# A change to a kernel

A Trainium2 kernel in raw Bass. Each change is traced through the code before it is run; then its result is given, and at the end why.

## The inputs

From the reference program:

~~~python
kernel_name = 'mk_decoder_preln_d2_seqx_r4_c01aa3'
~~~

The reference program's inputs, by name, type and shape:

~~~text
x: float32 [4, 1024, 256]
ctx_1024: float32 [4, 77, 256]
L0_attn_W_in: float32 [256, 1024]
L0_attn_conv_w: float32 [512, 4]
L0_attn_conv_b: float32 [512]
L0_attn_W_xproj: float32 [512, 48]
L0_attn_W_dt: float32 [16, 512]
L0_attn_b_dt: float32 [512]
L0_attn_A_log: float32 [512, 16]
L0_attn_D: float32 [512]
L0_attn_W_out: float32 [512, 256]
L0_ffn_router_w: float32 [256, 8]
L0_ffn_router_b: float32 [8]
L0_ffn_expert_w: float32 [8, 256, 256]
L0_ffn_expert_b: float32 [8, 256]
L1_attn_wq: float32 [256, 256]
L1_attn_wk: float32 [256, 256]
L1_attn_wv: float32 [256, 256]
L1_attn_wo: float32 [256, 256]
L1_xattn_Wq: float32 [256, 256]
L1_xattn_bq: float32 [256]
L1_xattn_Wk: float32 [256, 256]
L1_xattn_bk: float32 [256]
L1_xattn_Wv: float32 [256, 256]
L1_xattn_bv: float32 [256]
L1_xattn_Wo: float32 [256, 256]
L1_xattn_bo: float32 [256]
L1_ffn_wg: float32 [8, 256]
L1_ffn_bg: float32 [8]
L1_ffn_Wgate: float32 [8, 1024, 256]
L1_ffn_Wup: float32 [8, 1024, 256]
L1_ffn_Wdown: float32 [8, 256, 1024]
~~~

## The kernel

This version passes the check below. Parts that the changes do not touch are left out, as marked.

~~~python
from contextlib import ExitStack
import concourse.bass as bass
from concourse import mybir
import numpy as np
F32 = mybir.dt.float32
F32R = mybir.dt.float32r
BF16 = mybir.dt.bfloat16
I32 = mybir.dt.int32
U32 = mybir.dt.uint32
ALU = mybir.AluOpType
ACT = mybir.ActivationFunctionType
AX = mybir.AxisListType
P = 128
NB, SEQ, D = 4, 1024, 256
TOK = NB * SEQ
NT = TOK // P
KD = D // P
CH = 512
TC = CH // P
NCH = TOK // CH
# ... lines 21 to 24 left out
ST = 256
NST_TILES = TOP * TOK // ST + 8
def after(eng, sem, i, per, k=None):
    eng.wait_ge(sem, i * per + (per if k is None else k))
def free(eng, sem, i, per, back=2):
    if not isinstance(i, int) or i >= back:
        eng.wait_ge(sem, (i - back + 1) * per)
def n_positive(n):
    return not isinstance(n, int) or n > 0
def chunks(eng, n, mid, front, tail):
    front(0, 0)
    mid(0, 0)
    front(1, 1)
    tail(0, 0)
    with eng.Fori(1, n // 2) as j:
        mid(2 * j - 1, 1)
        front(2 * j, 0)
        tail(2 * j - 1, 1)
        mid(2 * j, 0)
        front(2 * j + 1, 1)
# ... lines 45 to 49 left out
class Kernel:
    def __init__(self, nc, ctx, io):
        self.nc, self.io, self.in_use = nc, io, []
        self.resid = self.sb(ctx, "resid", [P, NT, D])
# ... lines 54 to 63 left out
    def sem(self, ctx, name):
        self.in_use.append(self.nc.alloc_semaphore(name=name))
# ... lines 66 to 70 left out
class LayerNormFront:
    def __init__(self, K, ctx, tag, keep_rows=False):
        nc = K.nc
        self.K, self.nc = K, nc
        sb = lambda n, s, d=F32: K.sb(ctx, f"{tag}_{n}", s, d)
        self.stats = [sb(f"stats{p}", [P, TC, 6]) for p in range(2)]
        self.mv = [sb(f"mv{p}", [P, TC, 2]) for p in range(2)]
        self.veps = [sb(f"veps{p}", [P, TC]) for p in range(2)]
        self.rstd = [sb(f"rstd{p}", [P, TC]) for p in range(2)]
        self.xn = [sb(f"xn{p}", [P, TC, D]) for p in range(2)]
        self.xnT = [sb(f"xnT{p}", [P, KD, CH]) for p in range(2)]
        self.pT = [K.ps(ctx, f"{tag}_pT{k}", [P, CH]) for k in range(KD)]
        sem = lambda n: K.sem(ctx, f"{tag}_{n}")
# ... lines 84 to 89 stand in the diff
        after(eng, self.s_stats, i, TC)
        eng.sem_inc(self.K.held_vector)
        for t in range(TC):
# ... lines 93 to 98 stand in the diff
            nc.vector.tensor_scalar(self.xn[p][:, t, :], R[:, bass.ds(i * TC + t, 1), :].rearrange("p a d -> p (a d)"),
                                    self.mv[p][:, t, 0:1], self.rstd[p][:, t:t + 1],
                                    ALU.subtract, ALU.mult).then_inc(self.s_xn, 1)
    def gpsimd(self, eng, i, p):
        after(eng, self.s_veps, i, 1)
        self.nc.gpsimd.tensor_tensor(self.rstd[p][:, :], self.veps[p][:, :], self.K.minus_half[:, :],
                                     ALU.pow).then_inc(self.s_rstd, 1)
    def tensor(self, eng, i, p):
        after(eng, self.s_xn, i, TC)
        for k in range(KD):
            free(eng, self.s_xnT, i, KD, back=1)
            for t in range(TC):
                last = self.nc.tensor.transpose(self.pT[k][:, t * P:(t + 1) * P],
                                                self.xn[p][:, t, k * P:(k + 1) * P], self.K.ident[:, :])
            last.then_inc(self.s_pT, 1)
    def scalar(self, eng, i, p, s_used=None, per_used=None):
        if s_used is not None:
            free(eng, s_used, i, per_used)
        for k in range(KD):
            after(eng, self.s_pT, i, KD, k + 1)
            self.nc.scalar.copy(self.xnT[p][:, k, :], self.pT[k][:, :]).then_inc(self.s_xnT, 1)
def rows(R, i):
    return R[:, bass.ds(i * TC, TC), :]
def load_and_constants(K):
    nc, io = K.nc, K.io
    with ExitStack() as c:
# ... lines 125 to 127 left out
        def _(eng):
            eng.dma_start(K.resid[:, :, :], io["x"].rearrange("b (t p) d -> p (b t) d", p=P)).then_inc(s_x, 16)
# ... lines 130 to 141 left out
def store(K):
    nc, io = K.nc, K.io
    with ExitStack() as c:
# ... lines 145 to 147 left out
        def _(eng):
            eng.dma_start(io["out"].rearrange("b (t p) d -> p (b t) d", p=P), K.resid[:, :, :]).then_inc(s_out, 16)
            eng.wait_ge(s_out, 16)
def run_for(name, eng, ops):
    for op in ops:
        for who, fn in op:
            if who == name:
                fn(eng)
def interleave(main, other):
    out, done = [], 0
    for n, op in enumerate(main):
        out.append(op)
        upto = (n + 1) * len(other) // len(main)
        out += other[done:upto]
        done = upto
    return out
def mamba(K):
    nc, io, R = K.nc, K.io, K.resid
    DI = io["mb_D"].shape[0]
    ME = DI // P
    NST = io["mb_A_log"].shape[1]
    RANK = io["mb_wdt"].shape[0]
    NPROJ = RANK + 2 * NST
    TAPS = io["mb_conv_w"].shape[1]
    GN = 4
    NGR = NST // GN
    ITEMS = NGR * ME
    LO = 64
    with ExitStack() as c:
        ln = LayerNormFront(K, c, "ml")
        sb = lambda n, s, d=F32: K.sb(c, f"mb_{n}", s, d)
        sem = lambda n: K.sem(c, f"mb_s_{n}")
        w_in = sb("w_in_sb", [P, KD, 2 * DI])
        w_x = sb("w_x_sb", [P, ME, NPROJ])
        w_dt = sb("w_dt_sb", [RANK, DI])
        w_out = sb("w_out_sb", [P, ME, D])
        conv_w, conv_b = sb("conv_w_sb", [P, ME, TAPS]), sb("conv_b_sb", [P, ME])
        b_dt, skip = sb("b_dt_sb", [P, ME]), sb("skip", [P, ME])
# ... lines 186 to 188 left out
        proj = sb("proj", [NPROJ, CH])
        proj_hl = sb("proj_hl", [LO + NPROJ, CH], F32R)
        pick = sb("pick", [LO + NPROJ, 2 * NST])
        spread = sb("spread", [LO + NPROJ, 2 * NST], F32R)
# ... lines 193 to 195 left out
        b_rep = [sb(f"b_rep{q}", [P, GN, CH]) for q in range(2)]
        c_rep = [sb(f"c_rep{q}", [P, GN, CH]) for q in range(2)]
        decay = [sb(f"decay{q}", [P, GN, 1 + CH]) for q in range(2)]
        drive = [sb(f"drive{q}", [P, GN, 1 + CH]) for q in range(2)]
        hc = [sb(f"hc{q}", [P, GN, CH]) for q in range(2)]
# ... lines 201 to 203 left out
        yz = sb("yz", [P, ME, CH])
        pA = [K.ps(c, f"mb_pA{q}", [P, CH]) for q in range(2)]
        pY = [K.ps(c, f"mb_pY{m}", [P, CH]) for m in range(ME)]
        (s_in, s_c, s_a, s_sel, s_A, s_Ac, s_car, s_cv, s_xc, s_phl, s_sp, s_dv, s_dt, s_dtx, s_dA, s_dB, s_scan, s_keep, s_hc, s_y,
         s_yd, s_yz, s_o, s_res) = (sem(n) for n in (
# ... lines 209 to 224 stand in the diff
        def use(i, p, w, matmuls, read):
            out = pA[((p + 1) * USES + w) % 2]
            def pe(eng):
                if not isinstance(i, int) or i >= 0 or w >= 2:
                    used(eng, i, w - 2)
                matmuls(eng, out).then_inc(s_A, 1)
            def act(eng):
                eng.wait_ge(s_A, (i + 1) * USES + w + 1)
                read(eng, out).then_inc(s_Ac, 1)
            return [("tensor", pe), ("scalar", act)]
        def skip_uses(i, w, n):
            def act(eng):
                if (i, w) != (-1, 0):
                    used(eng, i, w - 1)
                eng.sem_inc(s_Ac, n)
            def pe(eng):
                if (i, w) != (-1, 0):
                    used(eng, i, w - 1)
                eng.sem_inc(s_A, n)
            return [[("tensor", pe), ("scalar", act)]]
# ... lines 245 to 257 stand in the diff
                                            start=(k == 0), stop=(k == KD - 1))
                return last
            return use(*window, w, matmuls, read)
        def project_in(i, p):
            ops = []
            def carry(eng):
                if later(i):
                    eng.wait_ge(s_cv, i * ME * TAPS)
                    eng.sem_inc(K.held_pool)
                if p == 0:
                    ins = nc.gpsimd.memset(u[:, :, 0:TAPS - 1], 0.0)
                else:
                    ins = nc.gpsimd.tensor_copy(u[:, :, 0:TAPS - 1], u[:, :, CH:CH + TAPS - 1])
                ins.then_inc(s_car, 1)
            ops.append([("gpsimd", carry)])
            for m in range(ME):
                def read(eng, out, m=m):
# ... lines 275 to 288 stand in the diff
                    nc.vector.tensor_scalar(a, u[:, m, 0:CH], conv_w[:, m, 0:1], None, ALU.mult).then_inc(s_cv, 1)
                    for j in range(1, TAPS):
                        after(eng, s_cv, i, ME * TAPS, m * TAPS + j)
                        nc.vector.scalar_tensor_tensor(a, u[:, m, j:j + CH], conv_w[:, m, j:j + 1], a,
                                                       ALU.mult, ALU.add).then_inc(s_cv, 1)
# ... lines 294 to 301 stand in the diff
                    after(eng, s_xc, i, ME, m + 1)
# ... lines 303 to 316 stand in the diff
                def read(eng, out, m=m):
                    if later(i):
                        last_of_m = i * ITEMS - ME + m + 1
                        eng.wait_ge(s_dB, 2 * last_of_m)
                        eng.wait_ge(s_dA, last_of_m)
                    nc.scalar.activation(dtx[:, m, :], out[:, :], ACT.Abs, bias=b_dt[:, m:m + 1]).then_inc(s_sp, 1)
                    return nc.scalar.activation(dt[:, m, :], out[:, :], ACT.Relu, bias=b_dt[:, m:m + 1])
                def act(eng, m=m):
# ... lines 325 to 327 left out
                    if m >= 2 or later(i):
                        eng.wait_ge(s_dt, i * ME + m - 1)
                    nc.scalar.activation(log1[m % 2][:, :], dtx[:, m, :], ACT.Ln, bias=1.0).then_inc(s_sp, 1)
                def dve(eng, m=m):
# ... lines 332 to 335 left out
                    if m >= 2 or later(i):
                        eng.wait_ge(s_dt, i * ME + m - 1)
                    ch.do(nc.vector.tensor_scalar(rest[:, :], dtx[:, m, :], 1.0, 1.0, ALU.add, ALU.subtract))
                    ch.do(nc.vector.tensor_tensor(rest[:, :], dtx[:, m, :], rest[:, :], ALU.subtract))
                    after(eng, s_sp, i, 3 * ME, 3 * m + 3)
                    ch.do(nc.vector.tensor_tensor(rest[:, :], log1[m % 2][:, :], rest[:, :], ALU.add))
                    nc.vector.tensor_tensor(dt[:, m, :], dt[:, m, :], rest[:, :], ALU.add).then_inc(s_dt, 1)
# ... lines 343 to 351 stand in the diff
                for n in range(GN):
                    row = half * NST + g * GN + n
                    def matmuls(eng, out, row=row):
                        if g == 0 and row == 0:
                            after(eng, s_phl, i, 2)
                        return nc.tensor.matmul(out[:, :], spread[:, row:row + 1].to_broadcast([LO + NPROJ, P]), proj_hl[:, :], start=True, stop=True)
                    def read(eng, out, rep=rep, n=n, half=half):
# ... lines 359 to 366 stand in the diff
            q = s % 2
            def act(eng):
                if s >= 2 or later(i):
                    eng.wait_ge(s_scan, i * ITEMS + s - 1)
                after(eng, s_dt, i, ME, m + 1)
                for n in range(GN):
                    last = nc.scalar.activation(decay[q][:, n, 1:], dt[:, m, :], ACT.Exp,
                                                scale=a_neg[:, m, g * GN + n:g * GN + n + 1])
                last.then_inc(s_dA, 1)
            def pool(eng):
                if s >= 2 or later(i):
                    eng.wait_ge(s_hc, i * ITEMS + s - 1)
                after(eng, s_dtx, i, ME, m + 1)
                used(eng, *bc_done(i, g, GN))
                nc.gpsimd.tensor_tensor(drive[q][:, :, 1:], dtx[:, m, :].unsqueeze(1).to_broadcast([P, GN, CH]),
# ... lines 382 to 384 left out
                else:
                    ins = nc.gpsimd.tensor_copy(drive[q][:, :, 0], carried[:, m, g * GN:(g + 1) * GN])
                ins.then_inc(s_dB, 1)
            def dve(eng):
                after(eng, s_dA, i, ITEMS, s + 1)
                after(eng, s_dB, i, 2 * ITEMS, 2 * s + 2)
                long = lambda T: T[q][:, :, :].rearrange("p n t -> p (n t)")
                nc.vector.tensor_tensor_scan(long(drive), long(decay), long(drive), 0.0, ALU.mult, ALU.add).then_inc(s_scan, 1)
                after(eng, s_scan, i, ITEMS, s + 1)
                if p == 0:
                    nc.vector.tensor_copy(carried[:, m, g * GN:(g + 1) * GN], drive[q][:, :, CH]).then_inc(s_keep, 1)
                used(eng, *bc_done(i, g, BC))
                if s >= 2 or later(i):
                    eng.wait_ge(s_y, i * ITEMS + s - 1)
                nc.vector.tensor_tensor(hc[q][:, :, :], drive[q][:, :, 1:], c_rep[g % 2][:, :, :], ALU.mult).then_inc(s_hc, 1)
            return [("scalar", act), ("gpsimd", pool), ("vector", dve)]
# ... lines 401 to 408 stand in the diff
                                            stop=(g == NGR - 1 and n == GN - 1))
                last.then_inc(s_y, 1)
            return [[("tensor", pe)]]
        def gates(i, p):
            ops = []
            for m in range(ME):
                def read(eng, out, m=m):
# ... lines 416 to 422 stand in the diff
            for m in range(ME):
                def dve(eng, m=m):
                    after(eng, s_y, i, ITEMS, ITEMS - ME + m + 1)
                    if m > 0 or later(i):
                        eng.wait_ge(s_yz, i * ME + m)
# ... lines 428 to 478 stand in the diff
        def _(eng):
            loads = [(w_in[:, :, :], io["mb_w_in"].rearrange("(k p) n -> p k n", p=P)),
                     (w_x[:, :, :], io["mb_w_x"].rearrange("(m p) n -> p m n", p=P)),
                     (w_dt[:, :], io["mb_wdt"]),
                     (w_out[:, :, :], io["mb_w_out"].rearrange("(m p) n -> p m n", p=P)),
                     (a_neg[:, :, :], io["mb_A_log"].rearrange("(m p) n -> p m n", p=P)),
                     (conv_w[:, :, :], io["mb_conv_w"].rearrange("(m p) j -> p m j", p=P))]
            for dst, name in ((conv_b, "mb_conv_b"), (b_dt, "mb_b_dt"), (skip, "mb_D")):
                loads.append((dst[:, :], io[name].rearrange("(m p) -> p m", p=P)))
# ... lines 488 to 492 left out
        def _(eng):
            eng.wait_ge(s_c, 1)
            for n, lo in enumerate((0, LO)):
                nc.gpsimd.affine_select(out=pick[:, :], in_=pick[:, :], compare_op=ALU.not_equal, fill=1.0,
                                        base=-(lo + RANK), pattern=[[-1, 2 * NST]], channel_multiplier=1).then_inc(s_sel, 1)
# ... lines 498 to 500 left out
        def _(eng):
# ... lines 502 to 507 left out
            nc.vector.tensor_copy(proj_hl[:, :], rests[0][0:LO + NPROJ, :]).then_inc(s_a, 1)
# ... lines 509 to 527 left out
def context_glu(K):
    nc, io, R = K.nc, K.io, K.resid
    with ExitStack() as c:
        ln = LayerNormFront(K, c, "cg")
# ... lines 532 to 540 left out
        s_in, s_now, s_h, s_gelu, s_g, s_o, s_res = (
# ... lines 542 to 548 left out
        def _(eng):
            def front(i, p):
                ln.gpsimd(eng, i, p)
                free(eng, s_h, i, 1)
                b = i // CPB
                nc.gpsimd.tensor_copy(ctxT_now[p][:, :, :], ctxT[:, bass.ds(b, 1), :, :].rearrange("p a k s -> p (a k) s")
                                      ).then_inc(s_now, 1)
            eng.wait_ge(s_in, 32)
            chunks(eng, NCH, nothing, front, nothing)
        @block.vector
        def _(eng):
            def tail(i, p):
                after(eng, s_gelu, i, 1)
                free(eng, s_o, i, 1)
                nc.vector.tensor_tensor(gT[p][:, :], gelu_h[p][:, :], pH[p][:, :], ALU.mult).then_inc(s_g, 1)
                after(eng, s_o, i, 1)
                nc.vector.tensor_tensor(rows(R, i), rows(R, i), pO[:, :, :], ALU.add).then_inc(s_res, 1)
            chunks(eng, NCH, nothing, lambda i, p: ln.vector(eng, i, p), tail)
        @block.scalar
        def _(eng):
# ... lines 569 to 572 left out
            chunks(eng, NCH, mid, lambda i, p: ln.scalar(eng, i, p, s_h, 1), nothing)
        @block.tensor
        def _(eng):
            def mid(i, p):
                after(eng, ln.s_xnT, i, KD)
# ... lines 578 to 583 left out
            def tail(i, p):
                after(eng, s_g, i, 1)
                free(eng, s_res, i, 1, back=1)
# ... lines 587 to 590 left out
                last.then_inc(s_o, 1)
            eng.wait_ge(s_in, 32)
            chunks(eng, NCH, mid, lambda i, p: ln.tensor(eng, i, p), tail)
class Chain:
    def __init__(self, eng, sem, i, size):
        self.eng, self.sem, self.i, self.size, self.n = eng, sem, i, size, 0
# ... lines 597 to 600 left out
    def done(self):
        assert self.n == self.size
def top1_experts(K):
    nc, io, R = K.nc, K.io, K.resid
    NE = io["t1_w"].shape[0]
    HALF = NE // 2
    with ExitStack() as c:
        ln = LayerNormFront(K, c, "t1")
# ... lines 609 to 625 left out
        pY = [K.ps(c, f"t1_pY{h}", [P, HALF, D]) for h in range(2)]
# ... lines 627 to 642 left out
        def _(eng):
            chunks(eng, NCH, nothing, lambda i, p: ln.gpsimd(eng, i, p), nothing)
        @block.vector
        def _(eng):
            def mid(i, p):
                after(eng, s_lg, i, 1)
                ch = Chain(eng, s_v, i, 8)
                ch.do(nc.vector.tensor_tensor(logit[:, :, :], logits_ps,
                                              router_b[:, :].unsqueeze(1).to_broadcast([P, TC, NE]), ALU.add))
# ... lines 652 to 655 left out
                ch.do(nc.vector.tensor_reduce(total[:, :], e[:, :, :], axis=AX.X, op=ALU.add))
# ... lines 657 to 671 left out
            def tail(i, p):
                after(eng, s_send, i, TC)
                for t in range(TC):
                    row = R[:, bass.ds(i * TC + t, 1), :].rearrange("p a d -> p (a d)")
                    after(eng, s_b, i, TC, t + 1)
                    nc.vector.tensor_tensor(row, row, bias_ps, ALU.add).then_inc(s_badd, 1)
# ... lines 678 to 690 left out
        def _(eng):
# ... lines 692 to 694 left out
            def tail(i, p):
                after(eng, s_sT, i, 1)
                free(eng, s_b, i, TC)
                nc.scalar.copy(sendT[p][:, :], pS[0:NE, :]).then_inc(s_sTc, 1)
            chunks(eng, NCH, mid, lambda i, p: ln.scalar(eng, i, p, s_y, G), tail)
        @block.tensor
        def _(eng):
# ... lines 702 to 709 left out
            def tail(i, p):
                def group(t, h):
# ... lines 712 to 743 left out
def _project_qkv(K, q_rows, k_rows, v_dram):
    nc, io = K.nc, K.io
    with ExitStack() as c:
        ln = LayerNormFront(K, c, "qk")
# ... lines 748 to 757 left out
        def _(eng):
# ... lines 759 to 765 left out
            for p in range(2):
                eng.wait_ge(s_out[p], 16 * (NCH // 2))
# ... lines 768 to 781 left out
        def _(eng):
            def tail(i, p):
                if not isinstance(i, int) or i >= 2:
                    eng.wait_ge(s_out[p], (i // 2) * 16)
                for t in range(TC):
                    after(eng, s_mm, i, TC, t + 1)
                    nc.scalar.copy(v_rows[p][:, t, :], pV[t % 2][:, :]).then_inc(s_v, 1)
# ... lines 789 to 807 left out
def _attend(K, q_rows, k_rows, v_dram):
    nc, io, R = K.nc, K.io, K.resid
# ... lines 810 to 815 left out
    HALF = NPOS // 2
    with ExitStack() as c:
# ... lines 818 to 843 left out
        (s_in, s_c, s_c2, s_hl, s_tq, s_tk, s_qT, s_kT, s_sc, s_max, s_nm, s_nmT, s_nmc, s_st, s_ex, s_pv, s_ob0, s_ob1,
         s_bk, s_inv, s_wei, s_wT, s_wTc, s_f, s_res) = (sem(n) for n in (
             "in", "c", "c2", "hl", "tq", "tk", "qTs", "kTs", "sc", "max", "nms", "nmTs", "nmc", "st", "ex", "pv", "ob0", "ob1",
             "bk", "invs", "weis", "wT", "wTc", "f", "res"))
        s_row = [sem(f"row{p}") for p in range(2)]
# ... lines 849 to 856 left out
        LAST = {(hf, kb % 2): (hf, kb) for s in SLOTS for hf, kb in s}
        FIRST = {}
# ... lines 859 to 861 left out
        def front(i, p):
# ... lines 863 to 887 left out
            def group(g):
                def pe(eng):
                    if g == 0:
                        after(eng, s_hl, i, 4)
                        if n_positive(i):
                            eng.wait_ge(s_nmc, i)
                    if g or n_positive(i):
                        eng.wait_ge(s_qT, i * 4 + g)
                        eng.wait_ge(s_kT, i * 4 + g)
                        eng.sem_inc(K.held_tensor)
                    for cc in range(4):
                        col = q_hl[p][:, 4 * g + cc, :, :, :].rearrange("p x y d -> p (x y d)").bitcast(F32)
                        last = nc.tensor.transpose(pF[0][0:PARTS, cc * P:(cc + 1) * P], col, K.ident[:, :])
                    last.then_inc(s_tq, 1)
                    for cc in range(4):
                        col = k_hl[p][:, 4 * g + cc, :, :, :].rearrange("p x y d -> p (x y d)").bitcast(F32)
                        last = nc.tensor.transpose(pF[1][0:PARTS, cc * P:(cc + 1) * P], col, K.ident[:, :])
                    last.then_inc(s_tk, 1)
                def out(T):
                    return T[0:PARTS, :, :].rearrange("x a (r c) -> x c a r", c=C16)[:, 4 * g:4 * g + 4, :, :]
                def act(eng):
# ... lines 909 to 911 left out
                    nc.scalar.copy(out(qT[p]), pF[0][0:PARTS, :].rearrange("x (c a r) -> x c a r", c=4, a=2)).then_inc(s_qT, 1)
# ... lines 913 to 920 left out
            def item(s):
                heads, qb = S_ITEMS[s]
                w = (qb + 1) * P
                def pe(eng):
                    if s == 0:
                        after(eng, s_qT, i, 4)
                        after(eng, s_kT, i, 4)
                    if s or n_positive(i):
                        eng.wait_ge(s_max, i * NS + s)
                    for a in heads:
                        for w0 in range(0, w, 512):
                            w1 = min(w, w0 + 512)
                            bank = a if len(heads) == 2 else w0 // 512
                            nc.tensor.matmul(pS[:, bank, 0:w1 - w0], qT[p][0:PARTS, a, qb * P:(qb + 1) * P],
                                             kT[p][0:PARTS, a, w0:w1], start=True, stop=(w1 < w))
                        last = nc.tensor.matmul(pS[:, bank, w1 - w0 - P:w1 - w0], ident_bf[:, :], mask_q[:, :],
                                                start=False, stop=True)
                    last.then_inc(s_sc, 1)
# ... lines 939 to 958 left out
            def act_max(eng):
# ... lines 960 to 962 left out
                nc.scalar.copy(nmT[p][:, :], pF[0][0:4 * QB, 0:P]).then_inc(s_nmc, 1)
# ... lines 964 to 970 left out
        def tail(i, p):
            ops = []
            def scores(g):
                def pe(eng):
                    if g == 0:
                        eng.wait_ge(s_row[p], (i // 2) * 32 + 32)
                    if g or n_positive(i):
                        eng.wait_ge(s_ex, i * NG + g)
                    for a in range(2):
                        at = 0
                        for n, (hf, kb) in enumerate(SLOTS[g]):
                            w = width(hf, kb)
                            diag = kb * P >= hf * HALF
                            q0 = HALF * (hf + 1) - w
                            last = nc.tensor.matmul(pE[:, a, at:at + w], kT[p][:, a, kb * P:(kb + 1) * P],
                                                    qT[p][:, a, q0:q0 + w], start=(n == 0), stop=not diag, skip_group_check=True)
                            if diag:
                                last = nc.tensor.matmul(pE[:, a, at:at + P], ident_bf[:, :], mask_k[:, :],
                                                        start=False, stop=True, skip_group_check=True)
                            at += w
                    last.then_inc(s_st, 1)
# ... lines 992 to 997 left out
            def product(g):
                def pe(eng):
                    if g == 0:
                        eng.wait_ge(s_v[p], (i // 2) * 32 + 32)
                        if n_positive(i):
                            eng.wait_ge(s_res, i)
                    after(eng, s_ex, i, NG, g + 1)
                    at = 0
                    for hf, kb in SLOTS[g]:
                        w = width(hf, kb)
                        for a in range(2):
                            j = 2 * a + kb % 2
                            first, final = FIRST[hf, kb % 2] == (hf, kb), LAST[hf, kb % 2] == (hf, kb)
                            last = nc.tensor.matmul(pO[hf][32 * j:32 * j + 32, HALF - w:HALF], v[p][:, a, kb, :],
                                                    e[g % 3][:, a, at:at + w], start=first, stop=final, skip_group_check=True)
                            if first and w < HALF:
                                last = nc.tensor.matmul(pO[hf][32 * j:32 * j + 32, 0:HALF - w], zero_bf[:, :],
                                                        ident_bf[:, 0:HALF - w], start=False, stop=True, skip_group_check=True)
                        at += w
                    last.then_inc(s_pv, 1)
# ... lines 1018 to 1023 left out
            def act_o(eng):
# ... lines 1025 to 1027 left out
                nc.scalar.copy(o_sb[:, 0, :], pO[0][:, :]).then_inc(s_ob0, 1)
# ... lines 1029 to 1056 left out
            def act_wT(eng):
# ... lines 1058 to 1060 left out
                nc.scalar.copy(weiT[:, :, :], pO[1][:, 0:D].rearrange("p (k q) -> p k q", k=KD)).then_inc(s_wTc, 1)
# ... lines 1062 to 1066 left out
            def dve_res(eng):
                after(eng, s_f, i, 1)
                row = flat(R[:, bass.ds(i, 1), :])
                nc.vector.tensor_tensor(row, row, pO[0][:, 0:D], ALU.add).then_inc(s_res, 1)
# ... lines 1071 to 1075 left out
        def both(tail_ops, front_ops):
            out, done = [], 0
            for n, op in enumerate(tail_ops):
                out.append(op)
                upto = (n + 1) * len(front_ops) // len(tail_ops)
                out += front_ops[done:upto]
                done = upto
# ... lines 1083 to 1138 left out
def cross_attention(K):
    nc, io, R = K.nc, K.io, K.resid
# ... lines 1141 to 1145 left out
    with ExitStack() as c:
        ln = LayerNormFront(K, c, "xa")
# ... lines 1148 to 1168 left out
        (s_in, s_own, s_kT, s_kTc, s_kd, s_vp, s_vc, s_q, s_qc, s_S, s_sub, s_v, s_exp, s_eT, s_eTc, s_pv, s_mix, s_mT,
         s_mTc, s_F, s_res, s_bo) = (sem(n) for n in (
# ... lines 1171 to 1192 left out
        def _(eng):
# ... lines 1194 to 1200 left out
            def tail(i, p, t, n):
                after(eng, s_res, n, 1)
                row = R[:, bass.ds(n, 1), :].rearrange("p a d -> p (a d)")
                nc.gpsimd.tensor_tensor(row, row, bo[:, :], ALU.add).then_inc(s_bo, 1)
# ... lines 1205 to 1207 left out
        def _(eng):
# ... lines 1209 to 1215 left out
            for b in range(NB):
                eng.wait_ge(s_vp, b + 1)
                nc.vector.tensor_tensor(v[:, b, :], pV[0:CTX, :], bv[0:CTX, :], ALU.add).then_inc(s_vc, 1)
            def tail(i, p, t, n):
# ... lines 1220 to 1244 left out
                row = R[:, bass.ds(n, 1), :].rearrange("p a d -> p (a d)")
                nc.vector.tensor_tensor(row, row, pX[:, 0:D], ALU.add).then_inc(s_res, 1)
            chunks(eng, NCH, nothing, lambda i, p: ln.vector(eng, i, p), tiles(tail))
        @block.scalar
        def _(eng):
# ... lines 1250 to 1260 left out
            def tail(i, p, t, n):
# ... lines 1262 to 1264 left out
                for g in range(4):
# ... lines 1266 to 1268 left out
                    nc.scalar.copy(eT[g % 2][:, :, :], pX[0:CTX, :].rearrange("s (h q) -> s h q", q=P)).then_inc(s_eTc, 1)
# ... lines 1270 to 1272 left out
                nc.scalar.copy(mixedT[:, :, :], pX[:, 0:D].rearrange("p (k q) -> p k q", k=KD)).then_inc(s_mTc, 1)
            chunks(eng, NCH, mid, lambda i, p: ln.scalar(eng, i, p, s_q, KD), tiles(tail))
        @block.tensor
        def _(eng):
# ... lines 1277 to 1312 left out
            def tail(i, p):
                scores(i, p, 0, i * TC)
                for t in range(TC):
                    n = i * TC + t
                    if n_positive(n):
                        eng.wait_ge(s_res, n)
# ... lines 1319 to 1344 left out
def top2_experts(K):
    NE = K.io["t2_router"].shape[1]
# ... lines 1347 to 1363 left out
def _route_top2(K, h_rows, weight, chosen, h_sorted):
    nc, io = K.nc, K.io
    NE = chosen[0].shape[2]
    ZT = 4
    with ExitStack() as c:
        ln = LayerNormFront(K, c, "r2")
# ... lines 1370 to 1383 left out
        s_in, s_lg, s_v, s_e, s_copy, s_w, s_z, s_zero = (sem(n) for n in ("in", "lg", "v", "e", "copy", "w", "z", "zero"))
# ... lines 1385 to 1404 left out
        def _(eng):
            nc.vector.memset(zeros[:, :, :], 0.0).then_inc(s_z, 1)
            def front(i, p):
                free(eng, s_copy, i, 1)
                ln.vector(eng, i, p)
# ... lines 1410 to 1455 left out
def _assign_slots(K, chosen, slot, expert_of):
    nc = K.nc
    NE = chosen[0].shape[2]
    LOG = ST.bit_length() - 1
    with ExitStack() as c:
# ... lines 1461 to 1465 left out
        upto = sb("upto", [P, NE, NT])
# ... lines 1467 to 1474 left out
        first = sb("first", [P, NE])
# ... lines 1476 to 1526 left out
def _scatter_rows(K, h_rows, slot, h_sorted):
    nc = K.nc
    BUFS = 4
    with ExitStack() as c:
        sb = lambda n, s, d=F32: K.sb(c, f"sc_{n}", s, d)
        sem = lambda n: K.sem(c, f"sc_{n}")
        row = [sb(f"row{q}", [P, D]) for q in range(BUFS)]
# ... lines 1534 to 1553 left out
        def _(eng):
            with eng.Fori(0, NT // BUFS) as r:
                for q in range(BUFS):
                    eng.wait_ge(s_fill, r * BUFS + q + 1)
                    eng.sem_inc(K.held_pool)
                    for k in range(TOP):
                        nc.gpsimd.indirect_dma_start(h_sorted, bass.IndirectOffsetOnAxis(ap=to[q][k][:, :], axis=0),
                                                     row[q][:, :], None).then_inc(s_out[q], 16)
            for q in range(BUFS):
                eng.wait_ge(s_out[q], NT // BUFS * 16 * TOP)
def _expert_tiles(K, expert_of, h_sorted, y_sorted):
    nc, io = K.nc, K.io
    NE, _, HID = io["t2_wgT"].shape
    HT = HID // P
    SP_ = ST // P
    PAIR = 2
    NP = HT // PAIR
    with ExitStack() as c:
# ... lines 1572 to 1578 left out
        silu = [sb(f"silu{q}", [P, PAIR, ST]) for q in range(2)]
        mT = [sb(f"mT{q}", [P, PAIR, ST]) for q in range(NP)]
        y = [sb(f"y{q}", [P, SP_, D]) for q in range(2)]
        pT = K.ps(c, "et_pT", [P, KD, ST])
# ... lines 1583 to 1588 left out
        s_tp, s_hT, s_gu, s_silu, s_m, s_o, s_y = (sem(n) for n in ("tp", "hTs", "gu", "silus", "m", "o", "ys"))
# ... lines 1590 to 1597 left out
        def _(eng):
            def load(i, q):
                if not isinstance(i, int) or i >= 2:
                    eng.wait_ge(s_o, i - 1)
# ... lines 1602 to 1617 left out
        def _(eng):
            def step(i, q):
                after(eng, s_tp, i, 1)
                nc.scalar.copy(hT[q][:, :, :], pT[:, :, :]).then_inc(s_hT, 1)
                for j in range(NP):
                    after(eng, s_gu, i, NP, j + 1)
                    if j >= 2 or n_positive(i):
                        eng.wait_ge(s_m, i * NP + j - 1)
                    nc.scalar.activation(silu[j % 2][:, :, :], pG[j % 2][:, :, :], ACT.Silu).then_inc(s_silu, 1)
            pairs_of_steps(eng, step)
        @block.vector
        def _(eng):
            def step(i, q):
                for j in range(NP):
                    after(eng, s_silu, i, NP, j + 1)
                    if n_positive(i) and j == 0:
                        eng.wait_ge(s_o, i)
                    nc.vector.tensor_tensor(mT[j][:, :, :], silu[j % 2][:, :, :], pU[j % 2][:, :, :], ALU.mult).then_inc(s_m, 1)
                after(eng, s_o, i, 1)
                if not isinstance(i, int) or i >= 2:
                    eng.wait_ge(s_out[q], (i // 2) * 16)
                nc.vector.tensor_copy(y[q][:, :, :], pO[q][:, :, :]).then_inc(s_y, 1)
            pairs_of_steps(eng, step)
        @block.tensor
        def _(eng):
# ... lines 1643 to 1661 left out
            def down(i, q, j):
# ... lines 1663 to 1670 left out
                if j == NP - 1:
                    last.then_inc(s_o, 1)
            def step(i, q, ahead):
                after(eng, s_hT, i, 1)
                eng.wait_ge(s_w[q], (i // 2) * 48 + 48)
                gate_up(i, q, 0)
                gate_up(i, q, 1)
                for j in range(2, NP):
                    down(i, q, j - 2)
                    gate_up(i, q, j)
                if ahead:
                    transpose(i + 1, 1 - q)
                down(i, q, NP - 2)
                down(i, q, NP - 1)
# ... lines 1685 to 1690 left out
def _combine(K, weight, slot, y_sorted):
    nc, R = K.nc, K.resid
    BUFS = 4
    with ExitStack() as c:
# ... lines 1695 to 1698 left out
        s_at, s_add = sem("at"), sem("add")
# ... lines 1700 to 1708 left out
        def _(eng):
            def slots(r, q):
# ... lines 1711 to 1728 left out
        def _(eng):
            def add(r, q):
                t = r * BUFS + q
                row = R[:, bass.ds(t, 1), :].rearrange("p a d -> p (a d)")
                eng.wait_ge(s_y[q], r * (16 * TOP) + 16 * TOP)
                for k in range(TOP):
                    w = weight[:, bass.ds(t, 1), k]
                    nc.vector.scalar_tensor_tensor(row, y[q][k][:, :], w, row, ALU.mult, ALU.add).then_inc(s_add, 1)
# ... lines 1737 to 1741 left out
        K = Kernel(nc, ctx, io)
# ... lines 1743 to 1763 left out
def kernel(**inputs):
# ... lines 1765 to 1768 left out
    for name, a in layout(inputs).items():
        arrays[f"in_{name}"] = a
        io[name] = nc.dram_tensor(f"in_{name}", a.shape, mybir.dt.from_np(a.dtype), kind="ExternalInput").ap()
    io["out"] = nc.dram_tensor("out", (NB, SEQ, D), F32, kind="ExternalOutput").ap()
# ... lines 1773 to 1775 left out
~~~

## The check

Each version is built for the chip and then run in the instruction-level simulator with its race detector on. The run must end, and the outputs must be finite and agree with the reference within bounds. A version can fail by a data race, a semaphore race, a deadlock, NaN or inf, wrong values, a read of memory that it has not written, or a refusal by the build. The simulator fills memory that was never written with NaN and refuses most reads of bytes that still belong to an earlier tile. The race detector takes semaphore waits and drains, with what follows from them, as order. Queue order serves between TensorE's matmuls and transposes, except in the row-tile case below; on another engine it does not order a compute instruction's write after an earlier compute instruction's read, whatever the distance. It also counts as data races, when nothing orders them, two engines on one PSUM bank and 32-partition quadrant, reads included; two matmuls from different row tiles of one tiling mode into one bank and quadrant; and two Pool instructions in which different Q7 cores both read or both write the same 16 partitions, the cores being counted from each operand's start partition. A wait on an engine's compute instruction covers its earlier compute instructions. Most reads of SBUF or PSUM bytes last written under another tensor's name are refused, padding included.

## Change 1, to the kernel above

~~~diff
--- before.py
+++ after.py
@@ -84,6 +84,9 @@
         self.s_stats, self.s_mv, self.s_veps = sem("stats"), sem("mv"), sem("veps")
         self.s_rstd, self.s_xn, self.s_pT, self.s_xnT = sem("rstd"), sem("xn"), sem("pT"), sem("xnT")
     def vector(self, eng, i, p):
+        self.statistics(eng, i, p)
+        self.normalise(eng, i, p)
+    def statistics(self, eng, i, p):
         nc, R = self.nc, self.K.resid
         for t in range(TC):
             nc.vector.bn_stats(self.stats[p][:, t, :], R[:, bass.ds(i * TC + t, 1), :].rearrange("p a d -> p (a d)")).then_inc(self.s_stats, 1)
@@ -93,6 +96,8 @@
             nc.vector.bn_aggr(self.mv[p][:, t, :], self.stats[p][:, t, :]).then_inc(self.s_mv, 1)
         after(eng, self.s_mv, i, TC)
         nc.vector.tensor_scalar(self.veps[p][:, :], self.mv[p][:, :, 1], EPS, None, ALU.add).then_inc(self.s_veps, 1)
+    def normalise(self, eng, i, p):
+        nc, R = self.nc, self.K.resid
         after(eng, self.s_rstd, i, 1)
         free(eng, self.s_pT, i, KD)
         for t in range(TC):
@@ -209,16 +214,16 @@
              "in", "c", "a", "sel", "A", "Ac", "car", "cv", "xc", "phl", "sp", "dv", "dt", "dtx", "dA", "dB", "scan", "keep",
              "hc", "y", "yd", "yz", "o", "res"))
         BC = 2 * GN
-        W_BC1, W_BC2, W_XC, W_BC3 = 0, BC, 2 * BC, 2 * BC + ME
-        W_PROJ = W_BC3 + BC
-        W_Z, W_BC0 = W_PROJ + 1, W_PROJ + 1 + ME
-        W_DT = W_BC0 + BC
-        USES = W_DT + ME
+        bc = lambda g, lo, hi: [(f"BC{g}", k) for k in range(lo, hi)]
+        ORDER = ([("DT3", 0)] + bc(1, 0, BC) + bc(2, 0, 4) + [("XC'", 0), ("XC'", 1)] + bc(2, 4, 6) + [("XC'", 2), ("XC'", 3)]
+                 + bc(2, 6, BC) + bc(3, 0, BC) + [("Z", m) for m in range(ME)] + [("PROJ'", 0)]
+                 + [("DT'", 0)] + bc("0'", 0, GN) + [("DT'", 1)] + bc("0'", GN, BC) + [("DT'", 2)])
+        USES = len(ORDER)
+        W = {name: w for w, name in enumerate(ORDER)}
         assert NGR == 4
-        window_bc = lambda i, g: (i, (None, W_BC1, W_BC2, W_BC3)[g]) if g else (i - 1, W_BC0)
+        window_bc = lambda i, g, k: (i, W[f"BC{g}", k]) if g else (i - 1, W["BC0'", k])
         def bc_done(i, g, n):
-            window, w = window_bc(i, g)
-            return window, w + n - 1
+            return window_bc(i, g, n - 1)
         def used(eng, i, w):
             eng.wait_ge(s_Ac, (i + 1) * USES + w + 1)
         later = lambda i: not isinstance(i, int) or i > 0
@@ -245,13 +250,17 @@
         def front(i, p):
             def act(eng):
                 if not isinstance(i, int) or i >= 2:
-                    used(eng, i - 2, W_Z + ME - 1)
+                    used(eng, i - 2, W["Z", ME - 1])
                 ln.scalar(eng, i, p)
-            return [[("vector", lambda eng: ln.vector(eng, i, p)), ("gpsimd", lambda eng: ln.gpsimd(eng, i, p)),
-                     ("tensor", lambda eng: ln.tensor(eng, i, p)), ("scalar", act)]]
+            def pe(eng):
+                if not isinstance(i, int) or i >= 2:
+                    eng.wait_ge(s_res, (i - 1) * TC)
+                ln.tensor(eng, i, p)
+            return ([("vector", lambda eng: ln.statistics(eng, i, p))], [("gpsimd", lambda eng: ln.gpsimd(eng, i, p))],
+                    [("vector", lambda eng: ln.normalise(eng, i, p))], [("tensor", pe), ("scalar", act)])
         def in_projection(i, p, window, w, col, read):
             def matmuls(eng, out):
-                if w == W_XC:
+                if w == W["XC'", 0]:
                     after(eng, ln.s_xnT, i, KD)
                 for k in range(KD):
                     last = nc.tensor.matmul(out[:, :], w_in[:, k, col:col + P], ln.xnT[p][:, k, :],
@@ -275,14 +284,14 @@
                     if m == 0:
                         after(eng, s_car, i, 1)
                     return nc.scalar.copy(u[:, m, TAPS - 1:], out[:, :])
-                ops.append(in_projection(i, p, (i - 1, 1 - p), W_XC + m, m * P, read))
+                ops.append(in_projection(i, p, (i - 1, 1 - p), W["XC'", m], m * P, read))
             return ops
         def convolve(i, p):
-            ops = []
+            ops, silus = [], []
             for m in range(ME):
                 def conv(eng, m=m):
                     after(eng, s_car, i, 1)
-                    used(eng, i - 1, W_XC + m)
+                    used(eng, i - 1, W["XC'", m])
                     a = xc[p][:, m, :]
                     if m == 0 and (not isinstance(i, int) or i >= 2):
                         eng.wait_ge(s_yd, (i - 1) * ME)
@@ -294,8 +303,9 @@
                 def silu(eng, m=m):
                     after(eng, s_cv, i, ME * TAPS, (m + 1) * TAPS)
                     nc.scalar.activation(xc[p][:, m, :], xc[p][:, m, :], ACT.Silu, bias=conv_b[:, m:m + 1]).then_inc(s_xc, 1)
-                ops.append([("vector", conv), ("scalar", silu)])
-            return ops
+                ops.append([("vector", conv)])
+                silus.append([("scalar", silu)])
+            return ops, silus
         def project(i, p):
             def matmuls(eng, out):
                 for m in range(ME):
@@ -303,14 +313,14 @@
                     last = nc.tensor.matmul(out[0:NPROJ, :], w_x[:, m, :], xc[p][:, m, :], start=(m == 0), stop=(m == ME - 1))
                 return last
             def parts(eng):
-                used(eng, i - 1, W_PROJ)
+                used(eng, i - 1, W["PROJ'", 0])
                 nc.vector.tensor_copy(proj_hl[0:NPROJ, :], proj[:, :]).then_inc(s_phl, 1)
                 after(eng, s_phl, i, 2, 1)
                 nc.vector.tensor_tensor(proj_hl[LO:LO + NPROJ, :], proj[:, :], proj_hl[0:NPROJ, :].bitcast(F32),
                                         ALU.subtract).then_inc(s_phl, 1)
-            return [use(i - 1, 1 - p, W_PROJ, matmuls, lambda eng, out: nc.scalar.copy(proj[:, :], out[0:NPROJ, :])), [("vector", parts)]]
+            return [use(i - 1, 1 - p, W["PROJ'", 0], matmuls, lambda eng, out: nc.scalar.copy(proj[:, :], out[0:NPROJ, :])), [("vector", parts)]]
         def step_sizes(i, p):
-            ops = []
+            sizes, products = [], []
             for m in range(ME):
                 def matmuls(eng, out, m=m):
                     return nc.tensor.matmul(out[:, :], w_dt[:, m * P:(m + 1) * P], proj[0:RANK, :], start=True, stop=True)
@@ -343,9 +353,10 @@
                 def pool(eng, m=m):
                     after(eng, s_dt, i, ME, m + 1)
                     nc.gpsimd.tensor_tensor(dtx[:, m, :], dt[:, m, :], xc[p][:, m, :], ALU.mult).then_inc(s_dtx, 1)
-                ops.append(use(i - 1, 1 - p, W_DT + m, matmuls, read) + [("scalar", act)])
-                ops.append([("vector", dve), ("gpsimd", pool)])
-            return ops
+                window = (i - 1, 1 - p, W["DT'", m]) if m < 3 else (i, p, W["DT3", 0])
+                sizes.append(use(*window, matmuls, read) + [("scalar", act), ("vector", dve)])
+                products.append([("gpsimd", pool)])
+            return sizes, products
         def broadcast(i, p, g):
             ops = []
             for half, rep in ((0, b_rep), (1, c_rep)):
@@ -359,8 +370,8 @@
                         if n == 0 and half == 0 and (g >= 2 or later(i)):
                             eng.wait_ge(s_hc, i * ITEMS + ME * (g - 1))
                         return nc.scalar.copy(rep[g % 2][:, n, :], out[:, :])
-                    w_i, w_0 = window_bc(i, g)
-                    ops.append(use(w_i, p if g else 1 - p, w_0 + half * GN + n, matmuls, read))
+                    w_i, w = window_bc(i, g, half * GN + n)
+                    ops.append(use(w_i, p if g else 1 - p, w, matmuls, read))
             return ops
         def item(i, p, g, m):
             s = g * ME + m
@@ -401,8 +412,8 @@
         def state_sum(i, p, g, m):
             s = g * ME + m
             def pe(eng):
-                if s == 0 and later(i):
-                    eng.wait_ge(s_res, i * TC)
+                if g == 0 and later(i):
+                    eng.wait_ge(s_yd, (i - 1) * ME + m + 1)
                 after(eng, s_hc, i, ITEMS, s + 1)
                 for n in range(GN):
                     last = nc.tensor.matmul(pY[m][:, :], K.ident[:, :], hc[s % 2][:, n, :], start=(g == 0 and n == 0),
@@ -416,7 +427,7 @@
                     if m == 0 and later(i):
                         eng.wait_ge(s_o, i * TC)
                     return nc.scalar.activation(yz[:, m, :], out[:, :], ACT.Silu)
-                ops.append(in_projection(i, p, (i, p), W_Z + m, DI + m * P, read))
+                ops.append(in_projection(i, p, (i, p), W["Z", m], DI + m * P, read))
             return ops
         def finish(i, p):
             ops = []
@@ -428,51 +439,94 @@
                     nc.vector.scalar_tensor_tensor(mix[:, :], xc[p][:, m, :], skip[:, m:m + 1], pY[m][:, :],
                                                    ALU.mult, ALU.add).then_inc(s_yd, 1)
                     after(eng, s_yd, i, ME, m + 1)
-                    used(eng, i, W_Z + m)
+                    used(eng, i, W["Z", m])
                     nc.vector.tensor_tensor(yz[:, m, :], yz[:, m, :], mix[:, :], ALU.mult).then_inc(s_yz, 1)
                 ops.append([("vector", dve)])
+            return ops
+        def project_out(i, p, fronts):
+            out = lambda t: ln.pT[t // 2][:, t % 2 * D:(t % 2 + 1) * D]
+            matmuls, adds = [], []
             for t in range(TC):
                 def pe(eng, t=t):
-                    after(eng, s_yz, i, ME)
+                    if t == 0:
+                        after(eng, s_yz, i, ME)
+                        eng.wait_ge(ln.s_xnT, fronts * KD)
                     for m in range(ME):
-                        last = nc.tensor.matmul(pY[t][:, 0:D], yz[:, m, t * P:(t + 1) * P], w_out[:, m, :],
+                        last = nc.tensor.matmul(out(t), yz[:, m, t * P:(t + 1) * P], w_out[:, m, :],
                                                 start=(m == 0), stop=(m == ME - 1))
-                    last.then_inc(s_o, 1)
+                    if t % 2:
+                        last.then_inc(s_o, 2)
                 def dve(eng, t=t):
-                    after(eng, s_o, i, TC, t + 1)
+                    after(eng, s_o, i, TC, (t // 2 + 1) * 2)
                     row = R[:, bass.ds(i * TC + t, 1), :].rearrange("p a d -> p (a d)")
-                    nc.vector.tensor_tensor(row, row, pY[t][:, 0:D], ALU.add).then_inc(s_res, 1)
-                ops.append([("tensor", pe), ("vector", dve)])
-            return ops
-        def scans(i, p, meanwhile):
+                    nc.vector.tensor_tensor(row, row, out(t), ALU.add).then_inc(s_res, 1)
+                matmuls.append([("tensor", pe)])
+                adds.append([("vector", dve)])
+            return matmuls, adds
+        def window(i, p, before=True, following=True):
+            n, pn = i + 1, 1 - p
+            group = [None] + [broadcast(i, p, g) for g in range(1, NGR)]
+            z = gates(i, p)
+            done = finish(i, p)
+            slots = [[] for _ in range(ITEMS)]
+            for g in range(1, NGR):
+                for k in range(BC):
+                    slots[ME * (g - 1) + k // 2].append(group[g][k])
+            if before:
+                late = finish(i - 1, pn)[2:]
+                matmuls, adds = project_out(i - 1, pn, i + 1)
+            sizes, products = step_sizes(i, p)
+            slots[0] = [sizes[3], products[2]] + slots[0] + (late if before else [])
+            slots[1] = slots[1] + [products[3]]
+            if before:
+                slots[2] += matmuls[:2]
+                slots[3] += matmuls[2:] + adds[:2]
+                slots[4] = slots[4] + adds[2:]
+            if following:
+                stats, power, normal, transposes = front(n, pn)
+                carried_in, *xs = project_in(n, pn)
+                convs, silus = convolve(n, pn)
+                proj_use, proj_parts = project(n, pn)
+                first = broadcast(n, pn, 0)
+                sizes, products = step_sizes(n, pn)
+                slots[0].append(stats)
+                slots[1].append(power)
+                slots[2].append(normal)
+                slots[4].append(carried_in)
+                slots[5] = [transposes] + slots[5] + xs[:2]
+                slots[6] += xs[2:]
+                for m in range(ME):
+                    slots[7 + m].append(convs[m])
+                slots[11] += z
+                slots[12] += silus
+                slots[13] += [proj_use, proj_parts]
+                slots[14] += [sizes[0]] + first[:GN]
+                slots[15] += [sizes[1], products[0]] + first[GN:] + [sizes[2], products[1]] + done[:2]
+            else:
+                slots[11] += z
+                slots[15] += done[:2]
             ops, waiting = [], []
-            for g in range(NGR):
-                other, done = meanwhile[g], 0
-                for m in range(ME):
-                    ops.append(item(i, p, g, m))
-                    upto = (m + 1) * len(other) // ME
-                    ops += other[done:upto] + waiting
-                    done, waiting = upto, state_sum(i, p, g, m)
+            for s in range(ITEMS):
+                g, m = s // ME, s % ME
+                ops += [item(i, p, g, m)] + slots[s] + waiting
+                waiting = state_sum(i, p, g, m)
             return ops + waiting
-        def step(i, p, following=True):
-            n, pn = i + 1, 1 - p
-            bc = [broadcast(i, p, g) for g in range(NGR)]
-            if not following:
-                return scans(i, p, [bc[1], bc[2], skip_uses(i, W_XC, ME) + bc[3], skip_uses(i, W_PROJ, 1) + gates(i, p)]) + finish(i, p)
-            conv = convolve(n, pn)
-            sizes = step_sizes(n, pn)
-            ops = scans(i, p, [interleave(bc[1], front(n, pn)),
-                               bc[2] + project_in(n, pn) + conv[:1],
-                               interleave(bc[3], conv[1:]) + project(n, pn),
-                               gates(i, p) + broadcast(n, pn, 0) + sizes[:6]])
-            return ops + interleave(finish(i, p), sizes[6:])
         def emit(name, eng):
-            start = (front(0, 0) + skip_uses(-1, 0, W_XC) + project_in(0, 0) + convolve(0, 0) + skip_uses(-1, W_BC3, BC)
-                     + project(0, 0) + skip_uses(-1, W_Z, ME) + broadcast(0, 0, 0) + step_sizes(0, 0))
-            run_for(name, eng, start + step(0, 0) + step(1, 1))
+            stats, power, normal, transposes = front(0, 0)
+            carried_in, *xs = project_in(0, 0)
+            convs, silus = convolve(0, 0)
+            sizes, products = step_sizes(0, 0)
+            first = broadcast(0, 0, 0)
+            skip = lambda i, a, b: skip_uses(i, W[a] if a else 0, (W[b] if b else USES) - (W[a] if a else 0))
+            start = ([stats, power, normal, transposes, carried_in] + skip(-1, None, ("XC'", 0)) + xs[:2]
+                     + skip(-1, ("BC2", 4), ("XC'", 2)) + xs[2:] + convs + silus + skip(-1, ("BC2", 6), ("PROJ'", 0))
+                     + project(0, 0) + [sizes[0]] + first[:GN] + [sizes[1]] + first[GN:] + [sizes[2]] + products[:2])
+            run_for(name, eng, start + window(0, 0, before=False) + window(1, 1))
             with eng.Fori(1, NB - 1) as b:
-                run_for(name, eng, step(2 * b, 0) + step(2 * b + 1, 1))
-            run_for(name, eng, step(NCH - 2, 0) + step(NCH - 1, 1, following=False))
+                run_for(name, eng, window(2 * b, 0) + window(2 * b + 1, 1))
+            run_for(name, eng, window(NCH - 2, 0) + window(NCH - 1, 1, following=False))
+            matmuls, adds = project_out(NCH - 1, 1, NCH)
+            run_for(name, eng, finish(NCH - 1, 1)[2:] + matmuls + adds)
         block = c.enter_context(nc.Block())
         assert ME == TC and TAPS <= CH
         @block.sync
~~~

### Trace

1. The diff, hunk by hunk:
   - `LayerNormFront.vector` splits into `statistics` and `normalise`.
   - `ORDER`/`W` replace the `W_*` constants; these index s_A, s_Ac and `pA[2]`.
   - `front` returns four ops; its PE part waits on s_res.
   - `in_projection`, `project_in`, `convolve` and `project` take the new indices. Silus (s_xc) are split off.
   - `step_sizes` returns sizes and products; DT3 moves to window i.
   - `broadcast` looks up each index per k.
   - `state_sum` waits on s_yd instead of s_res.
   - `gates` and `finish` are re-indexed. `project_out` writes `ln.pT` instead of pY, and s_o increments by 2.
   - `scans` and `step` give way to `window`, with 16 slot lists; `emit` has new skips, and an epilogue runs after the last window.

2. Length of `ORDER`, with ME = TC = 4, BC = 8, GN = 4: DT3 at 0; BC1 at 1..8; BC2 k 0..3 at 9..12; XC' 0,1 at 13,14; BC2 k 4,5 at 15,16; XC' 2,3 at 17,18; BC2 k 6,7 at 19,20; BC3 at 21..28; Z at 29..32; PROJ' at 33; DT'0 at 34; BC0' k 0..3 at 35..38; DT'1 at 39; BC0' k 4..7 at 40..43; DT'2 at 44. USES = 45, odd. `pA[((p + 1) * USES + w) % 2]` gives parity w for window -1 (p = 1) and 45 + w for window 0. The two banks alternate across the boundary.

3. Prologue: does the s_A count reach 45? `skip(-1, None, ("XC'", 0))` adds 13, xs[:2] makes 15, the BC2 skip adds 2 for 17, xs[2:] makes 19, and the skip from 19 to 33 adds 14 for 33. Project, DT'0, four broadcasts, DT'1, four more and DT'2 make 45. Both s_A and s_Ac end at 45, which is what window 0 starts from.

4. A middle window, i = 2. Slot 0 emits DT3 then BC1 k 0,1, and slots 1..3 emit k 2..7. Slot 4 emits BC2 k 0,1. Slot 5 emits k 2,3 and `xs[:2]`; slot 6 emits k 4,5 and `xs[2:]`; slot 7 emits k 6,7. Slots 8..11 emit BC3, then z, slot 13 PROJ', and slots 14,15 the DT'/BC0' mix. That is exactly `ORDER`, 45 uses.

5. Can the transposes and `project_out` collide on `ln.pT`? In window i the out-projection of i-1 sits in slots 2,3 and waits `eng.wait_ge(ln.s_xnT, fronts * KD)` with fronts = i+1: fronts 0..i have been copied out. The transposes of front i+1 in slot 5 wait s_res >= i * TC, so all adds through i-1 are finished. Each half-bank holds 256 fp32; group t = 0 is complete before t = 1 issues start=True. By the Trainium skill (PSUM — Partial Sum Buffer) that flag clears bits, not data, so the finished sum stays. DVE reads only after `last.then_inc(s_o, 2)` at odd t, waiting for 2 or 4: bank 0 is then no longer written. Clean.

6. pY: `finish(i)` m = 0,1 runs in slot 15 and m = 2,3 in slot 0 of the next window. Group 0 of `state_sum` waits s_yd >= (i-1)*4 + m + 1, the very increment of the DVE read of pY[m]. For i = 2, m = 3 that is 8. Ordered.

7. yz: `gates` waits s_o >= i * TC, so the out-projection of i-1 has read yz before slot 11 rewrites it. Late finishes multiply yz[2], yz[3] in slot 0, and `project_out` waits s_yz for all four. In the epilogue `finish(NCH - 1, 1)[2:]` precedes the matmuls. Closed.

8. dt/dtx: sizes[0] for n stands in slot 14 and its read needs s_dB and s_dA through item 12; sizes[1] and sizes[2] need items 13 and 14 in slot 15; sizes[3] needs item 15 in the following slot 0. All these items precede on their queues. Item 2 in window i needs s_dtx of m = 2, emitted in slot 0; item 3 needs products[3], in slot 1. `proj` is read by DT3 in slot 0 and rewritten only after PROJ' of the next chunk. proj_hl is rewritten after `used(eng, i - 1, W["PROJ'", 0])`, behind BC3's matmuls.

9. b_rep/c_rep: group 0 of n waits s_hc >= i*16 + 12, the last reader of rep[0]; group 1 waits s_hc >= i*16, which covers the previous group 3. xc[p] is rewritten behind s_yd >= (i-1)*4. No uncovered reuse is seen.

10. The last window, i = 7, `following=False`. The removed `step` put `skip_uses(i, W_XC, ME)` and `skip_uses(i, W_PROJ, 1)` in this case, because no next chunk fills those uses. Which lines stand in now? The else branch holds only `slots[11] += z` and `slots[15] += done[:2]`. `skip` exists in `emit` only and is called for window -1 only. Does anything else count XC'?

11. By hand. At entry s_A = s_Ac = 8*45 = 360. DT3, BC1 and BC2 k 0..3 are 13 uses, bringing both to 373. Next on TensorE is BC2 k = 4 with w = 15 (slot 6). Its `used(eng, i, w - 2)` waits s_Ac >= 360 + 13 + 1 = 374. In window 0 that 374-equivalent came from XC'0, whose matmul and copy are absent here. Only ScalarE increments s_Ac, through `use` reads and `skip_uses`; its next read is the k = 4 copy, which waits s_A >= 376 while s_A stays at 373. TensorE waits for 374 on s_Ac, ScalarE for 376 on s_A.

12. Could a later op on another queue release them? Only PE and ACT touch these counters, and both stand before it in program order. VectorE soon stops too: item 7 needs s_dA from item 7's Exps, which stand behind slot 6 on ScalarE. Nothing can advance.

13. Weighing: steps 3 to 9 found no race or wrong index in the prologue, in windows 0 to 6, or in the new bank sharing. Step 11 is independent of timing and is certain on every schedule: the run should stop in the eighth chunk with TensorE and ScalarE waiting on counts that nobody supplies. The forecast is a hang.

Verdict before the run: it deadlocks (chance of passing: 3 in 100).

### Result

The version failed with a data race.

~~~text
RaceCondition: Single-core race (core 0)
WRITE(mb_proj) without proper synchronization with prior op READ(mb_proj) which is PE instruction #21, but this WRITE is only synchronized with PE instructions through #20.
Prior Instruction I-4607 :  PE Matmult wait:S[mb_s_Ac]>=33 out=[dt.float32@mb_pA0_set:[[512, 128], [1, 512]]] in=[dt.float32@mb_proj_set:[[512, 16], [1, 512]], dt.float32@mb_w_dt_sb_set:[[512, 16], [1, 128]]] start_tensor_calc=True stop_tensor_calc=True tile_size=(32, 128) tile_position=(0, 0)  update:S[mb_s_A]++1
Current Instruction I-2796 : ACT TensorCopy wait:S[mb_s_A]>=34 out=[dt.float32@mb_proj_set:[[512, 48], [1, 512]]] in=[dt.float32@mb_pA1_set:[[512, 48], [1, 512]]]  update:S[mb_s_Ac]++1
~~~

## Trying a fix

The message sets ScalarE's copy into mb_proj (waits s_A>=34: PROJ', w=33, window -1) against TensorE's w_dt matmul, waiting s_Ac>=33: DT'0, w=34. `use` waits only for w-2, hence 34-2+1=33 copies. The PROJ' copy makes the 34th, so DT'0 can read `proj` before it is written. Before the change eight BC0 uses stood between them; `ORDER` now places ("DT'", 0) directly behind ("PROJ'", 0). DT'0 must wait for the PROJ' copy itself, in every window; a wait in its matmul callback leaves `ORDER` alone. The other DT' uses come late enough, and BC0', which reads `proj_hl`, has its own wait `after(eng, s_phl, i, 2)`. Steps 10 and 11 hold too: window 7 lacks XC' counts, so two must follow BC2 k=3 and two k=5. Nothing waits beyond Z there.

~~~diff
--- before.py
+++ after.py
@@ -324,4 +324,6 @@
             for m in range(ME):
                 def matmuls(eng, out, m=m):
+                    if m == 0:
+                        used(eng, i - 1, W["PROJ'", 0])
                     return nc.tensor.matmul(out[:, :], w_dt[:, m * P:(m + 1) * P], proj[0:RANK, :], start=True, stop=True)
                 def read(eng, out, m=m):
@@ -504,4 +506,6 @@
                 slots[15] += [sizes[1], products[0]] + first[GN:] + [sizes[2], products[1]] + done[:2]
             else:
+                slots[5] += skip_uses(i, W["XC'", 0], 2)
+                slots[6] += skip_uses(i, W["XC'", 2], 2)
                 slots[11] += z
                 slots[15] += done[:2]
~~~

DT'0 now waits s_Ac>=34 in window -1 and the matching count later; the PROJ' copy depends on nothing behind DT'0, so no cycle arises. In window 7 the skips raise 373 to 375 and 377 to 379, which BC2 k=4 and k=6 expect, and each skip waits for all earlier copies. The remaining risk is a reuse race further on that the first stop hid; the buffers followed through the windows and the epilogue look covered, so a pass is likely. Chance of passing: 83 in 100.

The patched version passed the check.

The patched version passes, so it is clear of the reported race and runs to the end; it was not run on a chip. The s_Ac wait cures the race and gives up nothing but the unsafe overlap of the PROJ' copy with DT'0. Moving a BC0' use between PROJ' and DT'0, in `ORDER` and in the lists that emit the uses, should also do (not run). The skips supply window 7's missing counts, but no run tested either hunk alone.

## Why change 1 failed

`use` makes TensorE wait only for the copy of use w - 2, which frees the `pA` bank. By itself it orders a matmul behind the producer of its other operand only when that producer is at w - 2 or earlier. Formerly DT stood at 41 and PROJ at 28, so the wait for 39 covered the copy.

The second fault has its own rule: each index of `ORDER` below the last one waited for needs its increments of s_A and s_Ac, even where the window has no such use.

Both rules come from the code. The Trainium skill (Trainium Architecture — The Big Picture) says that engines synchronise only through semaphores, so a chip could use stale or unwritten `proj` (not run).

The trace in hindsight. Step 8 missed the race. Its sentence "`proj` is read by DT3 in slot 0 and rewritten only after PROJ' of the next chunk." holds, but it covers the overwrite of an old value and not the first read of the new one. Step 2 had already listed PROJ' at 33 and DT'0 at 34; putting those into `used(eng, i, w - 2)` shows the gap, in the prologue and in every later window that projects. Step 13's "found no race" therefore falls too.

Steps 10 and 11 recount correctly. The hang of the last window follows from the printed code but was not seen in a run, since the race comes in the prologue. The patched version does not have it: its else branch calls `skip_uses` for the four XC' uses. The ranking erred by leaving the earlier fault out.

To carry over. When a change reorders uses that rotate over two buffers, recompute for each consumer that moved, or whose producer moved, whether its w - 2 bank wait still reaches the use that produces its other operand; adjacent uses lose that cover.
